# A change to a kernel

A Trainium2 kernel in raw Bass. Each change is traced through the code before it is run; then its result is given, and at the end why.

## The inputs

From the reference program:

~~~python
kernel_name = 'mk_adj_resnorm_d2_adj_r2_18570c'
_drawn_inputs = setup_inputs
def setup_inputs(seed: int=0):
    np.random.seed(seed)
    _w = jnp.asarray
    def _rec_inputs():
        import jax
        import jax.numpy as jnp
        _gk = jax.random.key(seed)
        x = -0.0005207 + 1.001 * jax.random.normal(jax.random.fold_in(_gk, 1), (4096, 128), jnp.float32)
        _a = jax.random.bernoulli(jax.random.fold_in(_gk, 2), 0.00390625, (4096, 4096))
        _a = jnp.logical_or(_a, jnp.swapaxes(_a, -1, -2))
        _a = jnp.logical_or(_a, jnp.eye(4096, dtype=bool))
        _af = _a.astype(jnp.float32)
        _af = _af * jax.random.uniform(jax.random.fold_in(_gk, 3), (4096, 4096), jnp.float32, 0.05, 5.41998)
        adj = _af
        return (x, adj)
    x, adj = _rec_inputs()
    def _L0_gnn_setup():
        import jax, jax.numpy as jnp
        import numpy as np
        N = 4096
        C = 128
        key = jax.random.key(seed)
        k1, k2, k3 = jax.random.split(key, 3)
        x = jax.random.normal(k1, (N, C), dtype=jnp.float32)
        evals = jax.random.uniform(k2, (N,), dtype=jnp.float32)
        evecs = jax.random.normal(k3, (N, N), dtype=jnp.float32)
        t = jnp.ones((1,), dtype=jnp.float32)
        return {'x': x, 'evals': evals, 'evecs': evecs, 't': t}
    _L0_gnn_all = _L0_gnn_setup()
    _L0_gnn_in = {k: v for k, v in _L0_gnn_all.items() if k in ('evals', 't')}
    del _L0_gnn_all
    def _L1_gnn_setup():
        import jax, jax.numpy as jnp
        import numpy as np
        key = jax.random.key(seed)
        k1, k2, k3, k4 = jax.random.split(key, 4)
        N, H = (4096, 128)
        inputs = jax.random.normal(k1, (N, H), dtype=jnp.float32)
        adj = jax.random.uniform(k2, (N, N), dtype=jnp.float32)
        W = jax.random.normal(k3, (H, H), dtype=jnp.float32)
        b = jax.random.normal(k4, (H,), dtype=jnpp.float32) if False else jax.random.normal(k4, (H,), dtype=jnp.float32)
        return {'inputs': inputs, 'adj': adj, 'W': W, 'b': b}
    _L1_gnn_all = _L1_gnn_setup()
    _L1_gnn_in = {k: v for k, v in _L1_gnn_all.items() if k in ('W', 'b')}
    del _L1_gnn_all
    return {'x': x, 'adj': adj, 'L0_gnn_evals': _L0_gnn_in['evals'], 'L0_gnn_t': _L0_gnn_in['t'], 'L1_gnn_W': _L1_gnn_in['W'], 'L1_gnn_b': _L1_gnn_in['b']}
def setup_inputs(seed=0):
    import zlib
    import numpy as np
    out = dict(_drawn_inputs(seed))
    spreads = {}
    factors = {}
    for name, (base, spread) in spreads.items():
        noise = np.random.default_rng([zlib.crc32(name.encode()), seed]).standard_normal(out[name].shape)
        drawn = base * np.exp(spread * noise) if base else spread * noise
        out[name] = jnp.asarray(drawn.astype(out[name].dtype))
    for name, factor in factors.items():
        out[name] = (out[name] * factor).astype(out[name].dtype)
    return out
~~~

## The kernel

This version passes the check below.

~~~python
import concourse.bass as bass
from concourse import mybir
from contextlib import ExitStack
from dataclasses import dataclass
@dataclass(frozen=True)
class Load:
    group: int
    wide: int
    buf: int
@dataclass(frozen=True)
class Step:
    load: int
    last_of_load: bool
    group: int
    unit: int
    half: int
    spectral: bool
    graph: bool
    visit: int
def spectral_then_graph_conv(nc, x, adj, evals, t, W, b, out):
    f32 = mybir.dt.float32
    f32r = mybir.dt.float32r
    ALU = mybir.AluOpType
    ACT = mybir.ActivationFunctionType
    P = 128
    N, C = x.shape
    assert C == P and N % (4 * P) == 0
    R = 4
    CW = 512
    NG = N // (R * P)
    NK = N // CW
    JB = CW // P
    NU = NG // 2
    PAIRS = 2 * NK
    LAST = NG - 1
    RING1 = 4
    RING = 6
    LAG = 3
    AHEAD = 2
    BUFS = 4
    BUFS3 = 6
    EPS = 1e-5
    QP = 32
    QN = P // QP
    RB = CW // QP
    WQ = 2 * CW // QN
    assert NG == NK == 8 and JB == R == QN
    def wides2(g):
        newest = (g - 1) // 2 if g else NU - 1
        known = [u for u in range(NU) if 2 * u + 1 < g and u != newest]
        unknown = [u for u in range(NU) if 2 * u + 1 >= g and u != newest]
        order = []
        while known or unknown:
            if unknown:
                order.append(unknown.pop(0))
            if known:
                order.append(known.pop(0))
        return order + [newest]
    ORDER3 = [(0, 0), (0, 1), (0, 2), (1, 1), (0, 3), (1, 2), (1, 3), (2, 1), (6, 3), (2, 2), (2, 3), (3, 2), (5, 3),
              (3, 3), (4, 2), (4, 3)]
    LOADS2 = [(g, u) for g in range(NG) for u in wides2(g)]
    WORK = []
    for n, (g, u) in enumerate(LOADS2):
        units = (2 * u + 1, 2 * u) if 2 * u + 1 == g else (2 * u, 2 * u + 1)
        for f in units:
            WORK.append((n, f, True, f < g, g))
            if n % NU == NU - 1 and g >= 2 and g % 2 == 0 and f == 2 * u:
                WORK.append((n - NU, g - 1, False, True, g))
    for i, (g, u) in enumerate(ORDER3):
        if i == 4:
            WORK.append((len(LOADS2) - 1, LAST, False, True, NG))
        for f in (2 * u, 2 * u + 1):
            WORK.append((len(LOADS2) + i, f, False, True, NG))
    NL = len(LOADS2) + len(ORDER3)
    LAST_STEP = [2 * max(i for i, w in enumerate(WORK) if w[0] == n) + 1 for n in range(NL)]
    LOADS = []
    END_OF_2 = 2 * max(i for i, w in enumerate(WORK) if w[2]) + 1
    free_at = {u: u - NU for u in range(BUFS)}
    for n, (g, u) in enumerate(LOADS2 + ORDER3):
        if n == len(LOADS2):
            free_at.update({u: END_OF_2 + RING for u in range(BUFS, BUFS3)})
        buf = min(free_at, key=free_at.get)
        LOADS.append(Load(g, u, buf))
        free_at[buf] = LAST_STEP[n]
    STEP = [Step(n, 2 * i + half == LAST_STEP[n], LOADS[n].group, f, half, spectral, graph, visit)
            for i, (n, f, spectral, graph, visit) in enumerate(WORK) for half in range(2)]
    STEPS = len(STEP)
    BEFORE = [next((m for m in range(n - 1, -1, -1) if LOADS[m].buf == LOADS[n].buf), None) for n in range(NL)]
    WHOLE_FROM = NK // 2
    def whole(s):
        st = STEP[s]
        return st.half == 1 and st.unit >= WHOLE_FROM and (st.visit < 3 and st.spectral or st.visit == NG)
    SPLIT = [s for s in range(STEPS) if not whole(s)]
    SPLIT_COUNT = {s: i + 1 for i, s in enumerate(SPLIT)}
    def on_vector(s):
        if STEP[s].visit == NG:
            return SPLIT_COUNT[s] % 10 == 0
        return SPLIT_COUNT[s] % 4 == 0 if STEP[s].visit < 3 else s % 4 == 2
    DVE_LO = [s for s in SPLIT if on_vector(s)]
    POOL_LO = [s for s in SPLIT if not on_vector(s)]
    LO_BY_DVE = {s: i + 1 for i, s in enumerate(DVE_LO)}
    LO_BY_POOL = {s: i + 1 for i, s in enumerate(POOL_LO)}
    LATE_POOL = [q for q in range(PAIRS) if q % 4 == 1]
    LATE_DVE = [q for q in range(PAIRS) if q % 4 != 1]
    FIRST2 = [min(s for s in range(STEPS) if STEP[s].spectral and STEP[s].group == g) for g in range(NG)]
    END2 = [max(s for s in range(STEPS) if STEP[s].spectral and STEP[s].group == g) for g in range(NG)]
    END3 = [max(s for s in range(STEPS) if STEP[s].graph and STEP[s].group == g) for g in range(NG)]
    ENDINGS = sorted(range(NG), key=END3.__getitem__)
    KEPT1_END = max(s for s in range(STEPS) if STEP[s].graph and STEP[s].group == 1 and STEP[s].visit < NG)
    BANK3 = {0: 7, 1: 2, 2: 3, 3: 4, 4: 5, 5: 6, 6: 7, 7: 2}
    LATE3 = {0: 0, 1: 1}
    def bank3(g, visit):
        return LATE3[g] if visit == NG and g in LATE3 else BANK3[g]
    FIRST3 = {}
    for s in range(STEPS):
        if STEP[s].graph:
            FIRST3.setdefault((STEP[s].group, bank3(STEP[s].group, STEP[s].visit)), s)
    FIRST_OF_BANK = set(FIRST3.values())
    POSITIONS = STEPS + LAG + 15
    def since2(p, g):
        return p - (END2[g] + LAG + 1)
    def since3(p, row):
        return p - (END3[ENDINGS[row]] + LAG + 1)
    def landed(n):
        return 16 * QN * sum(1 for m in range(n + 1) if LOADS[m].buf == LOADS[n].buf)
    def slot(s):
        return (s + RING1) % RING
    adj_x = adj.rearrange("(g p r) (k w) -> g k p r w", r=R, p=P, w=CW)
    x_n = x.rearrange("(g p r) c -> g p (r c)", p=P, r=R)
    adj_q = adj.rearrange("(v a e n) (u q w) -> v e u q n a w", v=NU, e=2, n=QP, q=QN, w=WQ)
    x_v = x.rearrange("(u a e h r) c -> u e a h (r c)", u=NU, e=2, h=QP // R, r=R)
    out_v = out.rearrange("(u a e h r) c -> u e a h (r c)", u=NU, e=2, h=QP // R, r=R)
    scratch = out[0:N // P].rearrange("a c -> (a c)")
    deg_by_tile = scratch.rearrange("(g p r) -> p g r", p=P, r=R)
    deg_by_group = scratch.rearrange("(u a e h r) -> u e a h r", u=NU, e=2, h=QP // R, r=R)
    def spread(a, m):
        return a.rearrange("p (i m) -> p m i", m=JB)[:, m]
    ctx = ExitStack()
    with ctx:
        def sb(name, shape, dt=f32):
            return ctx.enter_context(nc.sbuf_tensor(name, shape, dt))
        def sem(name):
            return ctx.enter_context(nc.semaphore(name))
        raw = sb("raw", [P, NK, R, CW])
        hi = sb("hi", [P, RING, 2 * CW], f32r)
        with nc.sbuf_tensor("vt", [P, RING, 2 * CW], f32) as vt:
            pass
        lo = sb("lo", [P, RING, 2 * CW], f32r)
        x_sb = sb("x_sb", [P, NG, R * C])
        with nc.sbuf_tensor("ev_t", [NU, 2 * CW], f32) as ev_t, nc.sbuf_tensor("ev_v", [NU, 2 * CW], f32) as ev_v:
            pass
        with nc.sbuf_tensor("late_raw", [P, BUFS3 - BUFS, 2 * R * CW], f32) as late_raw:
            pass
        s_hi = sb("s_hi", [P, N // P * C], f32r)
        s_lo = sb("s_lo", [P, N // P * C], f32r)
        with nc.sbuf_tensor("xg_hi", [P, 2, R * C], f32r) as xg_hi, \
                nc.sbuf_tensor("xg_lo", [P, 2, R * C], f32r) as xg_lo, \
                nc.sbuf_tensor("spec", [P, 2, 2 * CW], f32) as spec, nc.sbuf_tensor("xn", [P, 2, R * C], f32) as xn, \
                nc.sbuf_tensor("rsum", [P, NG, R * NK], f32) as rsum:
            pass
        p_hi = sb("p_hi", [P, N // P * C], f32r)
        p_lo = sb("p_lo", [P, N // P * C], f32r)
        full = sb("full", [P, NK - WHOLE_FROM, 2 * C])
        stage = sb("stage", [P, 2, CW])
        saves = sb("saves", [P, 2, CW])
        ones = sb("ones", [1, P])
        ident = sb("ident", [P, P])
        w_sb = sb("w_sb", [P, C])
        b_bc = sb("b_bc", [P, C])
        t_bc = sb("t_bc", [P, 1])
        neg_t = sb("neg_t", [P, 1])
        coef = sb("coef", [P, NK, JB])
        rows = sb("rows", [P, NG, R])
        deg = sb("deg", [P, NG, R])
        rdeg_tile = sb("rdeg_tile", [P, NG, R])
        rdeg = sb("rdeg", [P, NG, R])
        stats = sb("stats", [P, 2, R, 6])
        mv = sb("mv", [P, 2, R, 2])
        eps_sb = sb("eps_sb", [P, R])
        mhalf = sb("mhalf", [P, R])
        veps = sb("veps", [P, 2, R])
        rstd = sb("rstd", [P, 2, R])
        neg_mean = sb("neg_mean", [P, 2, R])
        shift = sb("shift", [P, 2, R])
        ps = ctx.enter_context(nc.psum_tensor("ps", [P, 8, CW], f32))
        def load_buffer(n):
            buf = LOADS[n].buf
            if buf >= BUFS:
                return late_raw[:, buf - BUFS, :]
            return raw[:, 2 * buf:2 * buf + 2].rearrange("p k r w -> p (k r w)")
        def acc2(g):
            return ps[:, g % 2, :]
        def acc3(g, visit):
            return ps[:, bank3(g, visit), :]
        raw_in = [sem(f"raw_in{k}") for k in range(NK)]
        block_in = [sem(f"block_in{u}") for u in range(BUFS3)]
        xn_in = [sem("xn_in_even"), sem("xn_in_odd")]
        x_in = [sem("x_in_even"), sem("x_in_odd")]
        w_in, b_in, ev_in, t_in, deg_out, deg_in = map(sem, ("w_in", "b_in", "ev_in", "t_in", "deg_out", "deg_in"))
        stored = sem("stored")
        ident0, ident_ready, mhalf_ready, eps_ready, ones_ready = map(
            sem, ("ident0", "ident_ready", "mhalf_ready", "eps_ready", "ones_ready"))
        negt_ready, ev_turned, evT_done, coef_ready = map(sem, ("negt_ready", "ev_turned", "evT_done", "coef_ready"))
        xhi_ready, x_ready = sem("xhi_ready"), sem("x_ready")
        hi1_ready, lo1_ready, pool_lo1_ready, mm1_done = map(sem, ("hi1_ready", "lo1_ready", "pool_lo1_ready", "mm1_done"))
        spec_out, sT_done, shi_ready, s_ready = map(sem, ("spec_out", "sT_done", "shi_ready", "s_ready"))
        vturned, hi_ready, lo_ready, pool_lo_ready, mm_done = map(
            sem, ("vturned", "hi_ready", "lo_ready", "pool_lo_ready", "mm_done"))
        acc_out, accT_done, h_ready, st2, mv2, ag2, ve2, pw2, rs2, x1_ready = map(
            sem, ("acc_out", "accT_done", "h_ready", "st2", "mv2", "ag2", "ve2", "pw2", "rs2", "x1_ready"))
        x1T_done, x1T_ready, xw_done, phi_ready, p_ready, saved = map(
            sem, ("x1T_done", "x1T_ready", "xw_done", "phi_ready", "p_ready", "saved"))
        deg_s, sum3, sumT_done, tanh_ready, y_ready = map(
            sem, ("deg_s", "sum3", "sumT_done", "tanh_ready", "y_ready"))
        st3, mv3, ag3, ve3, pw3, rs3, out_ready = map(sem, ("st3", "mv3", "ag3", "ve3", "pw3", "rs3", "out_ready"))
        def wait_lo1(eng, q):
            if q in LATE_POOL:
                eng.wait_ge(pool_lo1_ready, LATE_POOL.index(q) + 1)
            else:
                eng.wait_ge(lo1_ready, PAIRS * LAST + LATE_DVE.index(q) + 1)
        def wait_lo(eng, s):
            if on_vector(s):
                eng.wait_ge(lo_ready, LO_BY_DVE[s])
            else:
                eng.wait_ge(pool_lo_ready, LO_BY_POOL[s])
        def wait_slot(eng, s):
            if s >= RING:
                eng.wait_ge(mm_done, s - RING + 1)
            elif slot(s) < RING1:
                eng.wait_ge(mm1_done, PAIRS * LAST + PAIRS - RING1 + slot(s) + 1)
        def wait_buffer(eng, n):
            if LOADS[n].buf >= BUFS and BEFORE[n] is None:
                eng.wait_ge(mm_done, END2[LAST] + 1)
            elif BEFORE[n] is None:
                halves = range(4 * LOADS[n].buf, 4 * LOADS[n].buf + 4)
                wait_lo1(eng, max(q for q in halves if q in LATE_POOL))
                wait_lo1(eng, max(q for q in halves if q in LATE_DVE))
            else:
                eng.wait_ge(vturned, LAST_STEP[BEFORE[n]] + 1)
        def load_quarters(eng, n, quarters):
            ld = LOADS[n]
            for q in quarters:
                eng.dma_start(load_buffer(n)[q * QP:(q + 1) * QP].rearrange("p (a w) -> p a w", w=WQ),
                              adj_q[ld.group // 2, ld.group % 2, ld.wide, q]).then_inc(block_in[ld.buf], 16)
        blk = ctx.enter_context(nc.Block())
        @blk.sync
        def _(sp):
            def load1(src, k, freed=None, count=None):
                if freed is not None:
                    sp.compute_val(src.offset * 4)
                    sp.wait_ge(freed, count)
                sp.dma_start(raw[:, k], src).then_inc(raw_in[k], 16)
            def load_xn(v, par):
                sp.dma_start(xn[:, par, :], x_n[v]).then_inc(xn_in[par], 16)
            def visit1(v, par, v_index):
                for k in range(NK):
                    load1(adj_x[v_index, k], k, lo1_ready, (v - 1) * PAIRS + (2 * k + 2))
                    if k == 3 and par is not None:
                        sp.wait_ge(x_ready, v)
                        load_xn(v_index + 1, par)
            load_xn(0, 0)
            for k in range(NK):
                load1(adj_x[0, k], k)
                if k == 3:
                    load_xn(1, 1)
            with sp.Fori(0, NU - 1) as d:
                visit1(2 * d + 1, 0, 2 * d + 1)
                visit1(2 * d + 2, 1, 2 * d + 2)
            visit1(LAST, None, LAST)
            for n in range(NL):
                wait_buffer(sp, n)
                load_quarters(sp, n, (0, 1))
                g = n // NU
                if n % NU == NU - 1 and g < NG:
                    sp.dma_start(x_sb[:, g, :], x_v[g // 2, g % 2]).then_inc(x_in[g % 2], 16)
                if n == 2 * NU - 1:
                    sp.wait_ge(deg_s, 3)
                    sp.dma_start(deg_by_tile, rdeg_tile[:, :, :]).then_inc(deg_out, 16)
                if n == 3 * NU - 1:
                    sp.wait_ge(deg_out, 16)
                    for h in range(NG):
                        sp.dma_start(rdeg[:, h, :], deg_by_group[h // 2, h % 2]).then_inc(deg_in, 16)
        @blk.gpsimd
        def _(pool):
            nc.gpsimd.memset(ident[:, :], 0.0).then_inc(ident0, 1)
            pool.wait_ge(ident0, 1)
            nc.gpsimd.affine_select(out=ident[:, :], in_=ident[:, :], compare_op=ALU.not_equal, fill=1.0,
                                    base=0, pattern=[[-1, P]], channel_multiplier=1).then_inc(ident_ready, 1)
            nc.gpsimd.memset(mhalf[:, :], -0.5).then_inc(mhalf_ready, 1)
            nc.gpsimd.memset(eps_sb[:, :], EPS).then_inc(eps_ready, 1)
            nc.gpsimd.memset(ones[:, :], 1.0).then_inc(ones_ready, 1)
            pool.wait_ge(mhalf_ready, 1)
            pool.wait_ge(eps_ready, 1)
            for q in LATE_POOL:
                k, h = q // 2, q % 2
                pool.wait_ge(hi1_ready, PAIRS * LAST + (q + 1))
                nc.gpsimd.tensor_tensor(lo[:, q % RING1, :],
                                        raw[:, k, 2 * h:2 * h + 2, :].rearrange("p r n -> p (r n)"),
                                        hi[:, q % RING1, :].bitcast(f32), ALU.subtract).then_inc(pool_lo1_ready, 1)
            def inverse_deviation(par, n, mv_sem, ve_sem, pw_sem, rs_sem):
                pool.wait_ge(mv_sem, n + 1)
                nc.gpsimd.tensor_tensor(veps[:, par, :], mv[:, par, :, 1], eps_sb[:, :], ALU.add).then_inc(ve_sem, 1)
                pool.wait_ge(ve_sem, n + 1)
                nc.gpsimd.tensor_tensor(rstd[:, par, :], veps[:, par, :], mhalf[:, :], ALU.pow).then_inc(pw_sem, 1)
                pool.wait_ge(pw_sem, n + 1)
                nc.gpsimd.tensor_tensor(shift[:, par, :], neg_mean[:, par, :], rstd[:, par, :], ALU.mult)\
                    .then_inc(rs_sem, 1)
            for p in range(POSITIONS):
                if p < STEPS and not whole(p) and not on_vector(p):
                    pool.wait_ge(hi_ready, SPLIT_COUNT[p])
                    nc.gpsimd.tensor_tensor(lo[:, slot(p), :], vt[:, slot(p), :], hi[:, slot(p), :].bitcast(f32),
                                            ALU.subtract).then_inc(pool_lo_ready, 1)
                for g in range(NG):
                    if since2(p, g) == 4:
                        inverse_deviation(g % 2, g, mv2, ve2, pw2, rs2)
                for row in range(NG):
                    if since3(p, row) == 5:
                        inverse_deviation(row % 2, row, mv3, ve3, pw3, rs3)
        @blk.scalar
        def _(act):
            act.dma_start(t_bc[:, :], t.rearrange("(a n) -> a n", a=1).to_broadcast([P, 1])).then_inc(t_in, 16)
            act.dma_start(ev_t[:, :], evals.rearrange("(u w) -> u w", u=NU)).then_inc(ev_in, 16)
            act.dma_start(w_sb[:, :], W).then_inc(w_in, 16)
            act.dma_start(b_bc[:, :], b.rearrange("(a n) -> a n", a=1).to_broadcast([P, C])).then_inc(b_in, 16)
            act.wait_ge(evT_done, 1)
            act.wait_ge(negt_ready, 1)
            nc.scalar.activation(coef[:, :, :].rearrange("p (u e) m -> p u (e m)", e=2),
                                 ps[:, 0, :2 * JB * NU].rearrange("p (c u) -> p u c", u=NU), ACT.Exp,
                                 scale=neg_t[:, 0:1]).then_inc(coef_ready, 1)
            def split_x(count, par):
                act.wait_ge(xn_in[par], 16 * count)
                nc.scalar.activation(xg_hi[:, par, :], xn[:, par, :], ACT.Copy).then_inc(xhi_ready, 1)
            def chunk1(v, k):
                act.wait_ge(raw_in[k], 16 * v + 16)
                for h in range(2):
                    q = 2 * k + h
                    if not (isinstance(v, int) and v == 0 and q < RING1):
                        act.wait_ge(mm1_done, PAIRS * v + (q - RING1 + 1))
                    for r in (2 * h, 2 * h + 1):
                        last = nc.scalar.activation(hi[:, q % RING1, (r % 2) * CW:(r % 2 + 1) * CW],
                                                    raw[:, k, r, :], ACT.Copy,
                                                    accum_out=rsum[:, v, r * NK + k:r * NK + k + 1])
                    last.then_inc(hi1_ready, 1)
            def visit1(v, par, next_count):
                for k in range(NK):
                    chunk1(v, k)
                    if k == NK // 2:
                        split_x(next_count, 1 - par)
            def hi_step(s):
                act.wait_ge(vturned, s + 1)
                if not whole(s):
                    wait_slot(act, s)
                    nc.scalar.activation(hi[:, slot(s), :], vt[:, slot(s), :], ACT.Copy).then_inc(hi_ready, 1)
                more_loads(s)
            def more_loads(s):
                n = STEP[s].load
                if s == LAST_STEP[n] and n in BEFORE:
                    load_quarters(act, BEFORE.index(n), (2, 3))
            split_x(1, 0)
            visit1(0, 0, 1)
            with act.Fori(0, (NG - 2) // 2) as d:
                visit1(2 * d + 1, 1, d + 2)
                visit1(2 * d + 2, 0, d + 2)
            for i in range(NK + 4):
                if i < NK:
                    chunk1(LAST, i)
                if i >= 3 and i % 2 == 1 and i // 2 - 1 < NU:
                    wait_buffer(act, i // 2 - 1)
                    load_quarters(act, i // 2 - 1, (2, 3))
                if 0 <= (k := i - 4) < NK:
                    act.wait_ge(sT_done, k // 2 + 1)
                    if k == 0:
                        act.wait_ge(coef_ready, 1)
                    for jj in range(JB):
                        j = k * JB + jj
                        last = nc.scalar.activation(s_hi[:, j * C:(j + 1) * C], ps[:, k, jj * C:(jj + 1) * C],
                                                    ACT.Copy, scale=coef[:, k, jj:jj + 1])
                    if k >= WHOLE_FROM:
                        for jj in (2, 3):
                            last = nc.scalar.activation(full[:, k - WHOLE_FROM, (jj - 2) * C:(jj - 1) * C],
                                                        ps[:, k, jj * C:(jj + 1) * C], ACT.Copy,
                                                        scale=coef[:, k, jj:jj + 1])
                    last.then_inc(shi_ready, 1)
                if i >= NK + 2:
                    hi_step(i - NK - 2)
            def normalise(src, par, g, n, rs_sem, done):
                act.wait_ge(rs_sem, n + 1)
                for r in range(R):
                    last = nc.scalar.activation(x_sb[:, g, r * C:(r + 1) * C], src[:, r * C:(r + 1) * C], ACT.Identity,
                                                bias=shift[:, par, r:r + 1], scale=rstd[:, par, r:r + 1])
                last.then_inc(done, 1)
            def ending2(g, since):
                if since == 0:
                    act.wait_ge(mm_done, END2[g] + 1)
                    nc.scalar.activation(stage[:, 0, :], acc2(g), ACT.Copy).then_inc(acc_out, 1)
                if since == 7:
                    normalise(acc2(g), g % 2, g, g, rs2, x1_ready)
                if since == 9:
                    act.wait_ge(x1T_done, g + 1)
                    for r in range(R):
                        last = nc.scalar.activation(
                            stage[:, 1, :].rearrange("c (m q h r) -> c r q m h", m=JB, q=QN, r=R)[:, r],
                            acc2(g)[:, r * P:(r + 1) * P].rearrange("c (q m h) -> c q m h", q=QN, m=JB), ACT.Copy)
                    last.then_inc(x1T_ready, 1)
                if since == 11:
                    act.wait_ge(xw_done, g + 1)
                    if g >= WHOLE_FROM:
                        nc.scalar.activation(full[:, g - WHOLE_FROM, :], acc2(g)[:, 2 * C:4 * C], ACT.Copy)
                    nc.scalar.activation(p_hi[:, g * R * C:(g + 1) * R * C], acc2(g), ACT.Copy).then_inc(phi_ready, 1)
                    if g == 0:
                        nc.scalar.activation(saves[:, 0, :], acc3(0, 0), ACT.Copy).then_inc(saved, 1)
            def ending3(row, since):
                g, par = ENDINGS[row], row % 2
                acc = acc3(g, NG)
                if since == 0:
                    act.wait_ge(mm_done, END3[g] + 1)
                    act.wait_ge(xw_done, NG)
                    if row >= 2:
                        act.wait_ge(sumT_done, row - 1)
                    nc.scalar.activation(stage[:, par, :], acc, ACT.Copy).then_inc(sum3, 1)
                if since == 3:
                    act.wait_ge(sumT_done, row + 1)
                    act.wait_ge(deg_in, 16 * NG)
                    for r in range(R):
                        last = nc.scalar.activation(acc[:, r * C:(r + 1) * C], acc[:, r * C:(r + 1) * C], ACT.Tanh,
                                                    scale=rdeg[:, g, r:r + 1])
                    last.then_inc(tanh_ready, 1)
                if since == 9:
                    normalise(acc, par, g, row, rs3, out_ready)
                    act.wait_ge(out_ready, row + 1)
                    act.dma_start(out_v[g // 2, g % 2], x_sb[:, g, :]).then_inc(stored, 16)
            for p in range(AHEAD, POSITIONS):
                if p < STEPS:
                    hi_step(p)
                for g in range(NG):
                    ending2(g, since2(p, g))
                if p == KEPT1_END + LAG + 2:
                    act.wait_ge(mm_done, KEPT1_END + 1)
                    act.wait_ge(xw_done, 2)
                    nc.scalar.activation(saves[:, 1, :], acc3(1, 0), ACT.Copy).then_inc(saved, 1)
                for row in range(NG):
                    ending3(row, since3(p, row))
                if p == END2[LAST] + LAG + 1:
                    for n in range(NL):
                        if LOADS[n].buf >= BUFS and BEFORE[n] is None:
                            wait_buffer(act, n)
                            load_quarters(act, n, (2, 3))
            act.wait_ge(stored, 16 * NG)
        @blk.vector
        def _(dve):
            dve.wait_ge(t_in, 16)
            nc.vector.tensor_scalar(neg_t[:, :], t_bc[:, :], 1e-8, -1.0, ALU.max, ALU.mult).then_inc(negt_ready, 1)
            dve.wait_ge(ev_in, 16)
            for e in range(2):
                last = nc.vector.tensor_copy(
                    ev_v[:, e * CW:(e + 1) * CW].rearrange("u (m q i) -> u q m i", m=JB, q=QN),
                    ev_t[:, :].rearrange("u (q m e i) -> u e q m i", q=QN, m=JB, e=2)[:, e])
            last.then_inc(ev_turned, 1)
            def split_x(v, par):
                dve.wait_ge(xhi_ready, v + 1)
                nc.vector.tensor_tensor(xg_lo[:, par, :], xn[:, par, :], xg_hi[:, par, :].bitcast(f32),
                                        ALU.subtract).then_inc(x_ready, 1)
            def half1(v, k, h):
                q = 2 * k + h
                dve.wait_ge(hi1_ready, PAIRS * v + (q + 1))
                nc.vector.tensor_tensor(lo[:, q % RING1, :],
                                        raw[:, k, 2 * h:2 * h + 2, :].rearrange("p r n -> p (r n)"),
                                        hi[:, q % RING1, :].bitcast(f32), ALU.subtract).then_inc(lo1_ready, 1)
            def visit1(v, par):
                for k in range(NK):
                    half1(v, k, 0)
                    half1(v, k, 1)
                    if k == NK // 2:
                        split_x(v + 1, 1 - par)
            def turn_step(s):
                st = STEP[s]
                if st.half == 0:
                    dve.wait_ge(block_in[LOADS[st.load].buf], landed(st.load))
                wait_slot(dve, s)
                m = 2 * st.half
                nc.vector.transpose(
                    vt[:, slot(s), :].rearrange("p (m a i) -> p m a i", m=2, a=RB),
                    load_buffer(st.load).rearrange("p (a m e i) -> p e m a i", a=RB, m=JB, e=2)
                    [:, st.unit % 2, m:m + 2]).then_inc(vturned, 1)
            def lo_step(s):
                dve.wait_ge(hi_ready, SPLIT_COUNT[s])
                nc.vector.tensor_tensor(lo[:, slot(s), :], vt[:, slot(s), :], hi[:, slot(s), :].bitcast(f32),
                                        ALU.subtract).then_inc(lo_ready, 1)
            split_x(0, 0)
            for k in range(NK):
                half1(0, k, 0)
                half1(0, k, 1)
            split_x(1, 1)
            with dve.Fori(0, (NG - 2) // 2) as d:
                visit1(2 * d + 1, 1)
                visit1(2 * d + 2, 0)
            for i in range(NK + 4):
                for h in range(2):
                    if i < NK and 2 * i + h in LATE_DVE:
                        half1(LAST, i, h)
                if 0 <= (k := i - 2) < NK:
                    dve.wait_ge(mm1_done, PAIRS * LAST + 2 * k + 2)
                    u = k // 2
                    if u >= 2:
                        dve.wait_ge(sT_done, u - 1)
                    for e in range(2):
                        last = nc.vector.tensor_copy(
                            spec[:, u % 2, e * CW:(e + 1) * CW].rearrange("c (m q i) -> c q m i", m=JB, q=QN)
                            [:, 2 * (k % 2):2 * (k % 2) + 2],
                            ps[:, k, :].rearrange("c (q m e i) -> c e q m i", q=2, m=JB, e=2)[:, e])
                    last.then_inc(spec_out, 1)
                if 0 <= (k := i - 4) < NK:
                    dve.wait_ge(shi_ready, k + 1)
                    for jj in range(JB):
                        j = k * JB + jj
                        last = nc.vector.scalar_tensor_tensor(
                            out=s_lo[:, j * C:(j + 1) * C], in0=ps[:, k, jj * C:(jj + 1) * C],
                            scalar=coef[:, k, jj:jj + 1], in1=s_hi[:, j * C:(j + 1) * C].bitcast(f32),
                            op0=ALU.mult, op1=ALU.subtract)
                    last.then_inc(s_ready, 1)
                if i >= NK + 1:
                    turn_step(i - NK - 1)
            turn_step(3)
            assert not (whole(0) or on_vector(0) or whole(1) or on_vector(1))
            def degrees():
                nc.vector.tensor_reduce(rows[:, :, :], rsum[:, :, :].rearrange("p g (r k) -> p (g r) k", k=NK),
                                        mybir.AxisListType.X, ALU.add).then_inc(deg_s, 1)
                dve.wait_ge(deg_s, 1)
                nc.vector.tensor_scalar_add(deg[:, :, :], rows[:, :, :], 1.0).then_inc(deg_s, 1)
                dve.wait_ge(deg_s, 2)
                nc.vector.reciprocal(rdeg_tile[:, :, :], deg[:, :, :]).then_inc(deg_s, 1)
            def row_stats(src, par, st_sem):
                for r in range(R):
                    last = nc.vector.bn_stats(stats[:, par, r, :], src[:, r * C:(r + 1) * C])
                last.then_inc(st_sem, 1)
            def mean_and_var(par, n, st_sem, ag_sem, mv_sem):
                dve.wait_ge(st_sem, n + 1)
                for r in range(R):
                    last = nc.vector.bn_aggr(mv[:, par, r, :], stats[:, par, r, :])
                last.then_inc(ag_sem, 1)
                dve.wait_ge(ag_sem, n + 1)
                nc.vector.tensor_scalar(neg_mean[:, par, :], mv[:, par, :, 0], -1.0, None, ALU.mult).then_inc(mv_sem, 1)
            def ending2(g, since):
                par = g % 2
                if since == 2:
                    dve.wait_ge(accT_done, g + 1)
                    dve.wait_ge(x_in[par], 16 * (g // 2 + 1))
                    nc.vector.tensor_tensor(acc2(g), acc2(g), x_sb[:, g, :], ALU.add).then_inc(h_ready, 1)
                if since == 3:
                    dve.wait_ge(h_ready, g + 1)
                    row_stats(acc2(g), par, st2)
                if since == 4:
                    mean_and_var(par, g, st2, ag2, mv2)
                if since == 12:
                    dve.wait_ge(phi_ready, g + 1)
                    nc.vector.tensor_tensor(p_lo[:, g * R * C:(g + 1) * R * C], acc2(g),
                                            p_hi[:, g * R * C:(g + 1) * R * C].bitcast(f32), ALU.subtract)\
                        .then_inc(p_ready, 1)
            def ending3(row, since):
                g, par = ENDINGS[row], row % 2
                acc = acc3(g, NG)
                if since == 4:
                    dve.wait_ge(tanh_ready, row + 1)
                    nc.vector.tensor_tensor(acc, acc, x_sb[:, g, :], ALU.add).then_inc(y_ready, 1)
                if since == 5:
                    dve.wait_ge(y_ready, row + 1)
                    row_stats(acc, par, st3)
                    mean_and_var(par, row, st3, ag3, mv3)
            for p in range(AHEAD, POSITIONS):
                if p + AHEAD < STEPS:
                    turn_step(p + AHEAD)
                if p < STEPS and not whole(p) and on_vector(p):
                    lo_step(p)
                if p == PAIRS // 2:
                    degrees()
                for g in range(NG):
                    ending2(g, since2(p, g))
                for row in range(NG):
                    ending3(row, since3(p, row))
        @blk.tensor
        def _(pe):
            pe.wait_ge(ident_ready, 1)
            pe.wait_ge(ev_in, 16)
            pe.wait_ge(ev_turned, 1)
            for c in range(2 * JB):
                last = nc.tensor.transpose(ps[:, 0, c * NU:(c + 1) * NU], ev_v[:, c * P:(c + 1) * P], ident[:NU, :NU])
            last.then_inc(evT_done, 1)
            pe.wait_ge(coef_ready, 1)
            def chunk1(v, k, par, first, final):
                for h in range(2):
                    q = 2 * k + h
                    if final:
                        wait_lo1(pe, q)
                    else:
                        pe.wait_ge(lo1_ready, PAIRS * v + (q + 1))
                    for r in (2 * h, 2 * h + 1):
                        xh, xl = (a[:, par, r * C:(r + 1) * C] for a in (xg_hi, xg_lo))
                        ah, al = (a[:, q % RING1, (r % 2) * CW:(r % 2 + 1) * CW] for a in (hi, lo))
                        nc.tensor.matmul(ps[:, k, :], xh, ah, start=first and r == 0, stop=False)
                        nc.tensor.matmul(ps[:, k, :], xh, al, start=False, stop=False)
                        last = nc.tensor.matmul(ps[:, k, :], xl, ah, start=False, stop=final and r == R - 1)
                    last.then_inc(mm1_done, 1)
            def visit1(v, par, first=False):
                pe.wait_ge(x_ready, v + 1)
                for k in range(NK):
                    chunk1(v, k, par, first, False)
            def spectrum(u):
                pe.wait_ge(spec_out, 2 * u + 2)
                for c in range(2 * JB):
                    last = nc.tensor.transpose(ps[:, 2 * u + c // JB, c % JB * C:(c % JB + 1) * C],
                                               spec[:, u % 2, c * P:(c + 1) * P], ident[:, :])
                last.then_inc(sT_done, 1)
            def product(out_t, v_hi, v_lo, j, s, jj, start, stop):
                if whole(s):
                    return nc.tensor.matmul(out_t, full[:, STEP[s].unit - WHOLE_FROM, jj * C:(jj + 1) * C],
                                            vt[:, slot(s), jj * CW:(jj + 1) * CW], start=start, stop=stop)
                vh, vl = (a[:, j * C:(j + 1) * C] for a in (v_hi, v_lo))
                ah, al = (a[:, slot(s), jj * CW:(jj + 1) * CW] for a in (hi, lo))
                nc.tensor.matmul(out_t, vh, ah, start=start, stop=False)
                nc.tensor.matmul(out_t, vh, al, start=False, stop=False)
                return nc.tensor.matmul(out_t, vl, ah, start=False, stop=stop)
            def products(s):
                st = STEP[s]
                g = st.group
                first2 = st.spectral and s == FIRST2[g]
                first3 = s in FIRST_OF_BANK
                carried = st.visit == NG and g in LATE3
                if whole(s):
                    pe.wait_ge(vturned, s + 1)
                else:
                    wait_lo(pe, s)
                if st.spectral and g == 0:
                    pe.wait_ge(s_ready, st.unit + 1)
                if first2 and g >= 2:
                    pe.wait_ge(p_ready, g - 1)
                if st.graph:
                    pe.wait_ge(p_ready, st.unit + 1)
                if first3 and carried:
                    pe.wait_ge(p_ready, NG - 1 + LATE3[g])
                    pe.wait_ge(saved, LATE3[g] + 1)
                    nc.tensor.matmul(acc3(g, NG), ident[:, :], saves[:, LATE3[g], :], start=True, stop=False)
                if first3 and g == 6:
                    pe.wait_ge(saved, 1)
                if first3 and g == LAST:
                    pe.wait_ge(saved, 2)
                for jj in range(2):
                    j = st.unit * JB + 2 * st.half + jj
                    if st.spectral:
                        last = product(acc2(g), s_hi, s_lo, j, s, jj, first2 and jj == 0, s == END2[g] and jj == 1)
                    if st.graph:
                        last = product(acc3(g, st.visit), p_hi, p_lo, j, s, jj,
                                       first3 and not carried and jj == 0, s in (END3[g], KEPT1_END) and jj == 1)
                last.then_inc(mm_done, 1)
            visit1(0, 0, first=True)
            with pe.Fori(0, (NG - 2) // 2) as d:
                visit1(2 * d + 1, 1)
                visit1(2 * d + 2, 0)
            pe.wait_ge(x_ready, NG)
            for k in range(NK):
                chunk1(LAST, k, 1, False, True)
                if k >= 3 and k % 2 == 1:
                    spectrum(k // 2 - 1)
            spectrum(NU - 1)
            def ending2(g, since):
                if since == 1:
                    pe.wait_ge(acc_out, g + 1)
                    for r in range(R):
                        last = nc.tensor.transpose(acc2(g)[:, r * C:(r + 1) * C], spread(stage[:, 0, :], r), ident[:, :])
                    last.then_inc(accT_done, 1)
                if since == 8:
                    pe.wait_ge(x1_ready, g + 1)
                    for r in range(R):
                        last = nc.tensor.transpose(acc2(g)[:, r * P:(r + 1) * P], x_sb[:, g, r * C:(r + 1) * C],
                                                   ident[:, :])
                    last.then_inc(x1T_done, 1)
                if since == 10:
                    pe.wait_ge(x1T_ready, g + 1)
                    for m in range(JB):
                        out_t = acc2(g)[:, m * C:(m + 1) * C]
                        nc.tensor.matmul(out_t, stage[:, 1, m * P:(m + 1) * P], w_sb[:, :], start=True, stop=False)
                        nc.tensor.matmul(out_t, ones[:, :], b_bc[:1, :], start=False, stop=True)
                    nc.tensor.matmul(acc3(g, g), w_sb[:, :], stage[:, 1, :].rearrange("c (m q i) -> c q m i", m=JB, q=QN),
                                     start=g == 0, stop=False)
                    for m in range(JB):
                        last = nc.tensor.matmul(acc3(g, g)[:, m * P:(m + 1) * P], b_bc[:1, :], ones[:, :],
                                                start=False, stop=g == 0 and m == JB - 1)
                    last.then_inc(xw_done, 1)
            def ending3(row, since):
                if since == 1:
                    pe.wait_ge(sum3, row + 1)
                    for r in range(R):
                        last = nc.tensor.transpose(acc3(ENDINGS[row], NG)[:, r * C:(r + 1) * C],
                                                   spread(stage[:, row % 2, :], r), ident[:, :])
                    last.then_inc(sumT_done, 1)
            pe.wait_ge(w_in, 16)
            pe.wait_ge(b_in, 16)
            pe.wait_ge(ones_ready, 1)
            for p in range(AHEAD, POSITIONS):
                if 0 <= p - LAG < STEPS:
                    products(p - LAG)
                for g in range(NG):
                    ending2(g, since2(p, g))
                for row in range(NG):
                    ending3(row, since3(p, row))
_INS = ['x', 'adj', 'L0_gnn_evals', 'L0_gnn_t', 'L1_gnn_W', 'L1_gnn_b']
def kernel(**inputs):
    import numpy as _np
    import concourse.bacc as _bacc
    from concourse import mybir as _mybir
    from concourse.bass_utils import run_bass_kernel_spmd as _run
    nc = _bacc.Bacc("TRN2", target_bir_lowering=False, num_devices=1)
    arrays, args = {}, []
    for name in _INS:
        a = _np.ascontiguousarray(inputs[name])
        arrays[f"in_{name}_dram"] = a
        args.append(nc.dram_tensor(f"in_{name}_dram", a.shape, _mybir.dt.from_np(a.dtype), kind="ExternalInput").ap())
    shape = arrays["in_x_dram"].shape
    args.append(nc.dram_tensor("out_0_dram", shape, _mybir.dt.float32, kind="ExternalOutput").ap())
    spectral_then_graph_conv(nc, *args)
    r = _run(nc, [arrays], core_ids=[0])
    return r.results[0]["out_0_dram"]
~~~

## The check

Each version is built for the chip and then run in the instruction-level simulator with its race detector on. The run must end, and the outputs must be finite and agree with the reference within bounds. A version can fail by a data race, a semaphore race, a deadlock, NaN or inf, wrong values, a read of memory that it has not written, or a refusal by the build. The simulator fills memory that was never written with NaN and refuses most reads of bytes that still belong to an earlier tile.

## Change 1, to the kernel above

~~~diff
--- before.py
+++ after.py
@@ -47,28 +47,34 @@
     assert NG == NK == 8 and JB == R == QN
     def wides2(g):
         newest = (g - 1) // 2 if g else NU - 1
+        own = [g // 2] if g and g % 2 == 0 else []
         known = [u for u in range(NU) if 2 * u + 1 < g and u != newest]
-        unknown = [u for u in range(NU) if 2 * u + 1 >= g and u != newest]
+        unknown = [u for u in range(NU) if 2 * u + 1 >= g and u != newest and u not in own]
         order = []
         while known or unknown:
             if unknown:
                 order.append(unknown.pop(0))
             if known:
                 order.append(known.pop(0))
-        return order + [newest]
-    ORDER3 = [(0, 0), (0, 1), (0, 2), (1, 1), (0, 3), (1, 2), (1, 3), (2, 1), (6, 3), (2, 2), (2, 3), (3, 2), (5, 3),
-              (3, 3), (4, 2), (4, 3)]
+        return order + own + [newest]
+    ORDER3 = [(0, 1), (0, 2), (1, 1), (1, 2), (0, 3), (2, 2), (1, 3), (2, 3), (3, 2), (5, 3), (3, 3), (4, 3)]
     LOADS2 = [(g, u) for g in range(NG) for u in wides2(g)]
+    def own(g):
+        return LOADS2.index((g, g // 2))
     WORK = []
     for n, (g, u) in enumerate(LOADS2):
         units = (2 * u + 1, 2 * u) if 2 * u + 1 == g else (2 * u, 2 * u + 1)
         for f in units:
             WORK.append((n, f, True, f < g, g))
+            if n % NU == NU - 1 and g % 2 == 1 and f == 2 * u + 1:
+                WORK.append((own(g - 1), g - 1, False, True, g))
             if n % NU == NU - 1 and g >= 2 and g % 2 == 0 and f == 2 * u:
-                WORK.append((n - NU, g - 1, False, True, g))
+                WORK.append((own(g - 2), g - 1, False, True, g))
+                WORK.append((own(g - 1), g - 1, False, True, g))
     for i, (g, u) in enumerate(ORDER3):
         if i == 4:
-            WORK.append((len(LOADS2) - 1, LAST, False, True, NG))
+            WORK.append((own(LAST - 1), LAST, False, True, NG))
+            WORK.append((own(LAST), LAST, False, True, NG))
         for f in (2 * u, 2 * u + 1):
             WORK.append((len(LOADS2) + i, f, False, True, NG))
     NL = len(LOADS2) + len(ORDER3)
@@ -106,7 +112,8 @@
     END2 = [max(s for s in range(STEPS) if STEP[s].spectral and STEP[s].group == g) for g in range(NG)]
     END3 = [max(s for s in range(STEPS) if STEP[s].graph and STEP[s].group == g) for g in range(NG)]
     ENDINGS = sorted(range(NG), key=END3.__getitem__)
-    KEPT1_END = max(s for s in range(STEPS) if STEP[s].graph and STEP[s].group == 1 and STEP[s].visit < NG)
+    CARRIED_END = {g: max(s for s in range(STEPS) if STEP[s].graph and STEP[s].group == g and STEP[s].visit < NG)
+                   for g in (0, 1)}
     BANK3 = {0: 7, 1: 2, 2: 3, 3: 4, 4: 5, 5: 6, 6: 7, 7: 2}
     LATE3 = {0: 0, 1: 1}
     def bank3(g, visit):
@@ -115,7 +122,7 @@
     for s in range(STEPS):
         if STEP[s].graph:
             FIRST3.setdefault((STEP[s].group, bank3(STEP[s].group, STEP[s].visit)), s)
-    FIRST_OF_BANK = set(FIRST3.values())
+    FIRST_OF_BANK = {s for (g, bank), s in FIRST3.items() if (g, bank) != (0, BANK3[0])}
     POSITIONS = STEPS + LAG + 15
     def since2(p, g):
         return p - (END2[g] + LAG + 1)
@@ -407,8 +414,6 @@
                     if g >= WHOLE_FROM:
                         nc.scalar.activation(full[:, g - WHOLE_FROM, :], acc2(g)[:, 2 * C:4 * C], ACT.Copy)
                     nc.scalar.activation(p_hi[:, g * R * C:(g + 1) * R * C], acc2(g), ACT.Copy).then_inc(phi_ready, 1)
-                    if g == 0:
-                        nc.scalar.activation(saves[:, 0, :], acc3(0, 0), ACT.Copy).then_inc(saved, 1)
             def ending3(row, since):
                 g, par = ENDINGS[row], row % 2
                 acc = acc3(g, NG)
@@ -434,10 +439,11 @@
                     hi_step(p)
                 for g in range(NG):
                     ending2(g, since2(p, g))
-                if p == KEPT1_END + LAG + 2:
-                    act.wait_ge(mm_done, KEPT1_END + 1)
-                    act.wait_ge(xw_done, 2)
-                    nc.scalar.activation(saves[:, 1, :], acc3(1, 0), ACT.Copy).then_inc(saved, 1)
+                for g in CARRIED_END:
+                    if p == CARRIED_END[g] + LAG + 2:
+                        act.wait_ge(mm_done, CARRIED_END[g] + 1)
+                        act.wait_ge(xw_done, 2)
+                        nc.scalar.activation(saves[:, g, :], acc3(g, 0), ACT.Copy).then_inc(saved, 1)
                 for row in range(NG):
                     ending3(row, since3(p, row))
                 if p == END2[LAST] + LAG + 1:
@@ -649,7 +655,7 @@
                         last = product(acc2(g), s_hi, s_lo, j, s, jj, first2 and jj == 0, s == END2[g] and jj == 1)
                     if st.graph:
                         last = product(acc3(g, st.visit), p_hi, p_lo, j, s, jj,
-                                       first3 and not carried and jj == 0, s in (END3[g], KEPT1_END) and jj == 1)
+                                       first3 and not carried and jj == 0, s in (END3[g], CARRIED_END.get(g)) and jj == 1)
                 last.then_inc(mm_done, 1)
             visit1(0, 0, first=True)
             with pe.Fori(0, (NG - 2) // 2) as d:
@@ -683,7 +689,7 @@
                                      start=g == 0, stop=False)
                     for m in range(JB):
                         last = nc.tensor.matmul(acc3(g, g)[:, m * P:(m + 1) * P], b_bc[:1, :], ones[:, :],
-                                                start=False, stop=g == 0 and m == JB - 1)
+                                                start=False, stop=False)
                     last.then_inc(xw_done, 1)
             def ending3(row, since):
                 if since == 1:
~~~

### Trace

**Step 1. Hunks.**
- `wides2` gains `own`: this changes the order of `LOADS2`.
- `ORDER3` shrinks from 16 to 12 loads and now starts `(0, 1), (0, 2), (1, 1)`.
- `WORK` gains graph steps on loads `own(g)`: this touches `LAST_STEP`, buffers, `block_in`, `vturned` and `p_ready`.
- `CARRIED_END` replaces `KEPT1_END`.
- `FIRST_OF_BANK` drops `(0, 7)`.
- The ACT save of bank 7 moves out of `ending2` into the position loop, beside the save of bank 2: `saves`, `saved`.
- `stop` in `products` uses `CARRIED_END.get(g)`.
- The bias matmul of `ending2` has `stop=False`.

**Step 2. Load order.** `wides2` gives g0 [0,1,2,3], g1 [1,2,3,0], g2 [2,3,1,0], g3 [2,0,3,1], g4 [3,0,2,1], g5 [3,0,1,2], g6 [0,1,3,2], g7 [0,1,2,3]. So `own(0..7)` = 0, 7, 10, 15, 18, 23, 26, 31.

**Step 3. Step numbers**, as (load, unit).
- Visit 0: steps 0-15, `END2[0]` = 15.
- Visit 1: 28-29 (7,1), 30-31 (0,0), 32-33 (7,0). `END2[1]` = 33.
- Visit 2: 46-47 (11,0), 48-49 (0,1), 50-51 (7,1), 52-53 (11,1). `END2[2]` = 53.
- Odd visits have 18 steps and even visits from 2 on have 20, so `END2[3..7]` = 71, 91, 109, 129, 147.
- Late steps, as `ORDER3` entries: 148-151 (0,1), 152-155 (0,2), 156-159 (1,1), 160-163 (1,2). The two unit-7 steps follow at 164-165 (load 26) and 166-167 (load 31). Then 168-171 (0,3), and on to 199.

**Step 4. Is every (group, unit) product present exactly once?**
- Group 0: unit 0 in visit 1, unit 1 in visit 2, units 2-7 late.
- Group 1: unit 0, unit 1 in visit 2, units 2-7 late.
- Group 2: units 0-1, unit 2 in visit 3, unit 3 in visit 4, units 4-7 late.
- Group 3: units 0-2, unit 3, units 4-7 late.
- Group 4: units 0-3, 4, 5, then `(4, 3)`.
- Group 5: units 0-4, 5, then `(5, 3)`.
- Group 6: units 0-5, unit 6 in visit 7, unit 7 late.
- Group 7: units 0-6, unit 7 late.

All 64 are there. Each `own` load has wide `g // 2`, which holds the unit that `st.unit % 2` picks.

**Step 5. Do four buffers suffice?** `min(free_at, ...)` gives buffers 0,1,2,3,1,2,3,1 for loads 0-7, then 2,3,2,3,0,1,3,0 for 8-15, then 1,3,1,3,2,0,3,2 for 16-23, then 0,3,0,3,1,2,3,1 for 24-31. Loads 32-36 get 2,3,2,4,5. The tightest point is load 11, with loads 0, 7 and 10 held. It follows load 9 on buffer 3. Load 9 ends at step 41 and load 11 starts at step 46. ACT issues its quarters in `hi_step(41)`, and DVE waits on `block_in` in `turn_step(46)` at p = 44. Loads 10, 12, 18, 19 and 34 show the same gap of four steps. Overwrites are held back by `eng.wait_ge(vturned, LAST_STEP[BEFORE[n]] + 1)`, and `LAST_STEP` includes the new steps. No cycle forms here.

**Step 6. `p_ready` for the new steps in visits 1-7.** The line is `pe.wait_ge(p_ready, st.unit + 1)`. `p_ready` reaches g+1 at DVE position `END2[g]` + 16. The chain behind it is PE `xw_done` at +14, then ACT `phi_ready` at +15.
- Step 30 (unit 0) runs at PE p = 33, and PE's part was at p = 29.
- Step 48 (unit 1) runs at p = 51 against p = 47.
- Step 68 (unit 2) runs at p = 71 against p = 67.
- Step 144 (unit 6) runs at p = 147 against p = 143.

In each case PE has issued the producer four positions earlier.

**Step 7. Bank 7 flags.** `ending2(0)` at p = 29 writes `acc3(0, 0)` with `start=g == 0`. Steps 30-31 and 48-49 come later in PE's stream. They have `start=False` because `(0, 7)` left `FIRST_OF_BANK`. The Trainium skill, "PSUM — Partial Sum Buffer", states that matmuls start and complete in program order, and that a matmul without `first_mm` adds where the bit is set. The 512-column matmul at p = 29 set all the columns, and no other `start` lands on bank 7 in between. `stop` falls on step 49. The sums accumulate as intended.

**Step 8. The saves.** `CARRIED_END` = {0: 49, 1: 51}. The bank 7 copy is at ACT p = 54, after `mm_done` ≥ 50 and `xw_done` ≥ 2. The bank 2 copy is at p = 56, after `mm_done` ≥ 52. `saved` counts 1 for group 0 and 2 for group 1, which matches `LATE3[g] + 1`. The next writers are guarded by `pe.wait_ge(saved, 1)` (group 6, step 110) and `pe.wait_ge(saved, 2)` (group 7, step 130). The removed block carried no wait of its own. ScalarE may read PSUM and write SBUF. Both copies are ordered on each side.

**Step 9. Carried start of group 0.** Step 148 runs at PE p = 151: `pe.wait_ge(p_ready, NG - 1 + LATE3[g])` asks for 7. DVE gave that at p = 129 + 16 = 145, after its read of `acc2(6)`, which is bank 0. The wait is met.

**Step 10. Carried start of group 1: can its wait be met?** `FIRST3[(1, 1)]` is step 156, the first step of `(1, 1)`, now third in `ORDER3`. PE runs `products(p - LAG)`, so p = 159. There `first3 and carried` holds, and the wait is `p_ready` ≥ 7 + 1 = 8.
- `p_ready` has one increment per group, in DVE `ending2` at `since == 12`. The eighth belongs to g = 7, at p = 147 + 4 + 12 = 163, behind `dve.wait_ge(phi_ready, g + 1)`.
- The eighth `phi_ready` comes from ACT at `since == 11`, behind `act.wait_ge(xw_done, g + 1)`.
- The eighth `xw_done` comes from PE `ending2(7)` at `since == 10`, which is p = 161.

PE reaches p = 161 only after passing the wait at p = 159. As a check against the passing version: there `(1, 1)` was fourth, its first step was `END2[7]` + 13 and its position +16, after PE's +14. Here the step is `END2[7]` + 9 and the position +12, before +14. PE waits for DVE, DVE for ACT, and ACT for an instruction later in PE's own stream. The cycle is closed on every schedule.

**Step 11. Remaining places.**
- `late_raw` loads 35 and 36 wait for `mm_done` ≥ 148, which is reached before the stall.
- `x_in`: the x load of group 2 follows the wait for `vturned` ≥ 42, and DVE passed its group-0 wait at p = 21.
- `whole` selects no new step in visits 1-7, since those steps are not spectral.
- No allocation changes, and the `assert` on steps 0 and 1 holds as before.
- `ending3` starts at p = 165 + 4, beyond the stall.

**Step 12. Weighing.** Steps 4 to 9 and 11 close on quoted waits, so no race or bad read is expected before PE position 159. Step 10 shows a wait on `p_ready` ≥ 8 that depends on PE's own `xw_done` increment two positions later. This does not depend on timing. The forecast is a deadlock at step 156, with ACT stuck on `xw_done` and DVE stuck behind it.

Verdict before the run: it deadlocks (chance of passing: 2 in 100).

### Result

The version deadlocked.

~~~text
DeadlockException: Deadlock detected!
simulate(): machine quiescent with 23 timeline(s) still parked — deadlock:
  core 0 I-2177: parked on SemWait { wait: SyncWait { sync_type: semaphore, id: 159, ant_name: Some("x1T_done"), wait_mode: sem_ge_imm, wait_value: Some(8), wait_reg: None }, receive_overhead_ns: 8 }
  core 0 I-3308: parked on SemWait { wait: SyncWait { sync_type: semaphore, id: 148, ant_name: Some("mm_done"), wait_mode: sem_ge_imm, wait_value: Some(157), wait_reg: None }, receive_overhead_ns: 7 }
  core 0 I-378: parked on SemWait { wait: SyncWait { sync_type: semaphore, id: 144, ant_name: Some("vturned"), wait_mode: sem_ge_imm, wait_value: Some(164), wait_reg: None }, receive_overhead_ns: 0 }
  core 0 I-5766: parked on SemWait { wait: SyncWait { sync_type: semaphore, id: 163, ant_name: Some("p_ready"), wait_mode: sem_ge_imm, wait_value: Some(8), wait_reg: None }, receive_overhead_ns: 12 }
  core 0 I-685: parked on SemWait { wait: SyncWait { sync_type: semaphore, id: 145, ant_name: Some("hi_ready"), wait_mode: sem_ge_imm, wait_value: Some(148), wait_reg: None }, receive_overhead_ns: 35 }
[cut]
~~~

## Trying a fix

Step 10 found this fault: `p_ready` ≥ 8 is PE's carried start at step 156. `x1T_done` ≥ 8 parks ACT even before `xw_done`; `mm_done` ≥ 157 fits DVE's `turn_step(162)`. The listing is cut. Group 1 must first appear fourth, with a non-carried load not needing `p_ready` 8 third.

~~~diff
--- before.py
+++ after.py
@@ -58,5 +58,5 @@
                 order.append(known.pop(0))
         return order + own + [newest]
-    ORDER3 = [(0, 1), (0, 2), (1, 1), (1, 2), (0, 3), (2, 2), (1, 3), (2, 3), (3, 2), (5, 3), (3, 3), (4, 3)]
+    ORDER3 = [(0, 1), (0, 2), (2, 2), (1, 1), (1, 2), (0, 3), (1, 3), (2, 3), (3, 2), (5, 3), (3, 3), (4, 3)]
     LOADS2 = [(g, u) for g in range(NG) for u in wides2(g)]
     def own(g):
~~~

Group 1 now starts at step 160, PE position 163, after `xw_done` at 161. DVE's eighth `p_ready` at 163 first needs `mm_done` 160, supplied by step 159. `(2, 2)` needs only `p_ready` 6. Load positions and buffers stay; `whole` and the split counts follow the new units. Endings two rows apart are at least eight steps apart, enough for shared `stage` and statistics. The remaining risk is an unseen race in the shortened tail. Chance of passing: 88 in 100.

The patched version passed the check.

The run confirms that the build, the race detector and the values accept the patched order; the patched version was not run on a chip. The patch cures the fault: it moves one load, adds no wait, and keeps all of the change's reuse. "Group 1 must first appear fourth" is too strict: fourth is the earliest place, and a later one also meets the wait. "Non-carried" is too strict as well: a group 0 load such as `(0, 2)` could stand third, with `(2, 2)` second, since its carried start needs only `p_ready` 7. No other printed place needs mending for this fault.

## Why change 1 failed

The rule comes from the code: a wait can be met only by work issued before it in the engine's own stream, or by work that does not depend on that engine passing it.

Before the change `(1, 1)` was fourth, at `END2[7]` + 13. That is exactly the bound, because DVE's own slot waits on the way to the eighth `p_ready` need the step before it.

A chip would hang too (not run): the Trainium skill, "Debugging Trainium Hangs", lists unsatisfiable semaphore waits as a cause of hangs.

The trace in hindsight. Step 10 decided it, and its dependency through `xw_done` at 161 is real.

Step 12 is false in "ACT stuck on `xw_done` and DVE stuck behind it". ACT parks earlier, on `x1T_done`, at position 160, because PE issues that increment after `products(156)` at position 159. DVE likely parks at 160 in `wait_slot` for step 162, behind PE directly. The trace missed these shorter cycles.

The load orders, step numbers and buffer list of steps 2, 3 and 5 recount correctly. The `vturned` 164 wait fits load 39 following load 35 on buffer 4. The trace named no second fault, and the run of the patched version showed none.

To carry over. When a schedule list is shortened or reordered in a kernel with hand-placed semaphores, recompute the position of each wait that moves. Check that the whole chain behind the awaited increment, including the producer's own slot waits, needs nothing the waiting engine issues at or after that wait.
